# A change to a kernel

A Trainium2 kernel in raw Bass. Each change is traced through the code before it is run; then its result is given, and at the end why.

## The inputs

The reference program's inputs, by name, type and shape:

~~~text
dense_ctx: float32 [512, 16]
ids: int32 [512, 40]
tbl_0: float32 [12500, 32]
tbl_1: float32 [1000, 32]
tbl_2: float32 [12500, 32]
tbl_3: float32 [1000, 32]
tbl_4: float32 [12500, 32]
tbl_5: float32 [1000, 32]
tbl_6: float32 [1250, 32]
tbl_7: float32 [12500, 32]
tbl_8: float32 [1250, 32]
tbl_9: float32 [1000, 32]
tbl_10: float32 [1250, 32]
tbl_11: float32 [125000, 32]
tbl_12: float32 [12500, 32]
tbl_13: float32 [1250, 32]
tbl_14: float32 [125000, 32]
tbl_15: float32 [12500, 32]
tbl_16: float32 [12500, 32]
tbl_17: float32 [1000, 32]
tbl_18: float32 [1250, 32]
tbl_19: float32 [1000, 32]
tbl_20: float32 [12500, 32]
tbl_21: float32 [1000, 32]
tbl_22: float32 [12500, 32]
tbl_23: float32 [1000, 32]
tbl_24: float32 [1000, 32]
tbl_25: float32 [1250, 32]
tbl_26: float32 [12500, 32]
tbl_27: float32 [1250, 32]
tbl_28: float32 [1250, 32]
tbl_29: float32 [1000, 32]
tbl_30: float32 [125000, 32]
tbl_31: float32 [125000, 32]
tbl_32: float32 [12500, 32]
tbl_33: float32 [12500, 32]
tbl_34: float32 [1250, 32]
tbl_35: float32 [125000, 32]
tbl_36: float32 [125000, 32]
tbl_37: float32 [1250, 32]
tbl_38: float32 [1000, 32]
tbl_39: float32 [1250, 32]
W_top1: float32 [796, 512]
b_top1: float32 [512]
W_top2: float32 [512, 256]
b_top2: float32 [256]
W_top3: float32 [256, 1]
L0_rec_bilinear_matrices: float32 [780, 32, 32]
~~~

## The kernel

This version passes the check below.

~~~python
from contextlib import ExitStack
import numpy as np
import concourse.bass as bass
from concourse import mybir
F32 = mybir.dt.float32
I32 = mybir.dt.int32
I16 = mybir.dt.int16
U16 = mybir.dt.uint16
U8 = mybir.dt.uint8
BF16 = mybir.dt.bfloat16
ALU = mybir.AluOpType
ACT = mybir.ActivationFunctionType
P = 128
BATCH, FIELDS, DIM, DENSE = 512, 40, 32, 16
BT = BATCH // P
G = P // DIM
GROUPS = FIELDS // G
COUPLES = GROUPS // 2
SPLIT = (3, 0)
UNITS = GROUPS * GROUPS // 2 - 1
PER_BLOCK = DIM // G
BLOCKS = -(-UNITS // PER_BLOCK)
FIRST_UNITS = UNITS - (BLOCKS - 1) * PER_BLOCK
N1, N2 = 512, 256
M1, M2 = N1 // P, N2 // P
FIELD = [
    [1, 3, 5, 9], [17, 19, 21, 23], [0, 2, 4, 7], [6, 8, 10, 13], [12, 15, 16, 20],
    [18, 25, 27, 28], [22, 26, 32, 33], [11, 14, 30, 31], [35, 36, 24, 29], [38, 34, 37, 39],
]
HOT_POS = [0, 1, 3, 5]
HOT_ROWS = [8, 8, 10, 10]
HOTS = len(HOT_POS)
MAX_ROWS = max(HOT_ROWS)
ROUND = [(o, r) for o in range(HOTS) for r in range(HOT_ROWS[o])]
GATHER_POS = [t for t in range(GROUPS) if t not in HOT_POS]
GATHERS = len(GATHER_POS)
CHUNKS = BATCH // DIM
UNIT = []
for c in range(COUPLES):
    UNIT += [(t, u) for t in (2 * c, 2 * c + 1) for u in range(2 * c) if (t, u) != SPLIT]
    UNIT += [(2 * c, 2 * c), (2 * c + 1, 2 * c + 1)]
FREE_ROW = [1, 0, 1, 2, 3]
STARS = [
    [None, "a0 a2 a3 b0", "a0 a3 b0 b1", "a0 b0 b1 b2", "a0 b1 b2 b3", "a0 a1 b2 b3", "a0 a1 a2 b3", "a0 a1 a2 a3"],
    ["a1 a2 a3 b0", None, "a1 a3 b0 b1", "a1 b0 b1 b2", "a1 b1 b2 b3", "a0 a1 b2 b3", "a0 a1 a2 b3", "a0 a1 a2 a3"],
    ["a1 a2 a3 b0", "a2 a3 b0 b1", None, "a2 b0 b1 b2", "a2 b1 b2 b3", "a0 a2 b2 b3", "a0 a1 a2 b3", "a0 a1 a2 a3"],
    ["a3 b0 b1 b2", "a0 a3 b0 b1", "a0 a1 a3 b0", None, "a3 b1 b2 b3", "a2 a3 b2 b3", "a1 a2 a3 b3", "a0 a1 a2 a3"],
]
MIX_RING = 2
def leaves(g, s):
    star = STARS[FREE_ROW[g // 2]][G * (g % 2) + s]
    return star and [(g - g % 2 + "ab".index(v[0]), int(v[1])) for v in star.split()]
def mix_row(g, s):
    free = FREE_ROW[g // 2]
    return s - (s > free) if g % 2 == 0 else s
def mix_slot(g, s):
    return GROUPS + 3 * (g % (2 * MIX_RING)) + mix_row(g, s)
def partner(t, u, s):
    if t != u:
        return t
    if t % 2 == 0 and s == FREE_ROW[t // 2]:
        return SPLIT[0] if t > 0 else t
    if t % 2 == 1 and s == G - 1:
        return t ^ 1
    return mix_slot(t, s)
def moving(t, u, s):
    return SPLIT[1] if t == u and 0 < t and t % 2 == 0 and s == FREE_ROW[t // 2] else u
def place(t, u, s):
    return s ^ int(partner(t, u, s & ~1) > partner(t, u, s | 1))
def mix_pieces(g):
    pieces = []
    for s in range(G):
        if leaves(g, s) is None or (g % 2 == 1 and s == G - 1):
            continue
        for jj, (source, q) in enumerate(leaves(g, s)):
            if jj > 0 and pieces[-1][2] == source and pieces[-1][3] + pieces[-1][4] == q:
                pieces[-1][4] += 1
            else:
                pieces.append([mix_slot(g, s), jj, source, q, 1])
    return pieces
HEAD_AFTER = 2
W1_EARLY = 5
Y_SLOTS = 3
PROD_UNITS = 4
LAG = 2
WARM = 14
HOT_RING = 6
UPPER_LEAD = 2
BY_SCALAR = {14: 0, 33: 1}
ONES_RING = 2
EARLY_UNIT = {31: 0, 35: 1}
PIECE_RING = 2
HOT_BANK = [(0, 1), (2, 3), (4, 5), (6, 7)]
MAT_CHUNKS = [2, 2, 4, 4, 6, 6, 8, 8, 9]
MAT0 = [sum(MAT_CHUNKS[:c]) for c in range(len(MAT_CHUNKS) + 1)]
SEL_COLS = DIM - G
LATE_BLOCK = BLOCKS - 2
LATE_PARTS = (2, 3)
L1_HALF = BATCH // 2
L1_STEP = [(b, m) for b in range(BLOCKS - 1) for m in range(M1) if b < LATE_BLOCK or m not in LATE_PARTS]
LATE_SLOT = [(2 * UNITS - 3 + n) % Y_SLOTS for n in range(Y_SLOTS)]
LATE_BANK = [2 * LATE_SLOT[1], 2 * LATE_SLOT[1] + 1, 2 * LATE_SLOT[0], 2 * LATE_SLOT[0] + 1]
LATE_READ = [2 * UNITS - 1, 2 * UNITS - 1, 2 * UNITS - 2, 2 * UNITS - 2]
L2_BANK = [2 * LATE_SLOT[2], 2 * LATE_SLOT[2] + 1]
QUARTERS = 4
AFTER = {
    "l1": list(range(5, UNITS)),
    "turn": [2, 7, 17, 23, 31, 39],
}
def place_of(k):
    if k < FIRST_UNITS:
        return 0, k
    b, r = divmod(k - FIRST_UNITS, PER_BLOCK)
    return b + 1, r
def last_unit(b):
    return FIRST_UNITS + b * PER_BLOCK - 1
def schedule():
    steps = []
    for k in range(UNITS + LAG):
        if k < UNITS:
            steps.append(("unit", k))
        if k >= LAG:
            steps.append(("sum", k - LAG))
            b, r = place_of(k - LAG)
            if k - LAG == last_unit(b):
                steps.append(("z", b))
        steps += [("l1", n) for n, after in enumerate(AFTER["l1"]) if after == k]
    return steps
def picked(o):
    return sum(HOT_ROWS[:o + 1])
def first_round(o):
    return sum(HOT_ROWS[:o])
def bass_dlrm_tower(nc, ids, rows, hot_ids, numbers, negatives, hot_tables, dense, mats, w1, b1, w2, b2, w3, select, out):
    steps = schedule()
    def x_there(engine, t):
        if t in HOT_POS:
            engine.wait_ge(x_out, 2 * HOT_POS.index(t) + 2)
        else:
            engine.wait_ge(turned, GATHER_POS.index(t) + 1)
    vector_rounds = [j for j in range(len(ROUND)) if j not in BY_SCALAR]
    scalar_rounds = [j for j in range(len(ROUND)) if j in BY_SCALAR]
    with ExitStack() as ctx:
        def sb(name, shape, dt=F32):
            return ctx.enter_context(nc.sbuf_tensor(name, shape, dt))
        def ps(name, shape, dt=F32):
            return ctx.enter_context(nc.psum_tensor(name, shape, dt))
        def sem(name):
            return ctx.enter_context(nc.semaphore(name))
        ids_sb = sb("ids_sb", [P, 2, GATHERS * CHUNKS], I32)
        row = sb("row", [P, GATHERS * CHUNKS], I32)
        x_rows = sb("x_rows", [P, GATHERS, CHUNKS, DIM])
        xt = sb("xt", [P, GROUPS + 3 * 2 * MIX_RING, BATCH])
        m_sb = sb("m_sb", [P, UNITS, P])
        prod = sb("prod", [P, PROD_UNITS, G, BATCH])
        z_t = sb("z_t", [P, BLOCKS, BATCH])
        y = sb("y", [P, P])
        w2_sb = sb("w2_sb", [P, M1, N2])
        w3_sb = sb("w3_sb", [P, M2, DIM])
        b1_sb = sb("b1_sb", [P, M1])
        b2_sb = sb("b2_sb", [P, M2])
        sel = sb("sel", [P, SEL_COLS + DIM])
        hot_id = sb("hot_id", [P, HOTS, G * BATCH], I16)
        number = sb("number", [P, HOTS, MAX_ROWS])
        negative = sb("negative", [P, len(BY_SCALAR) + 1])
        hot = sb("hot", [P, HOT_RING, G, BATCH], BF16)
        table = sb("table", [P, HOTS, G, MAX_ROWS * DIM])
        plane = sb("plane", [P, PIECE_RING, 2, G, MAX_ROWS * DIM], BF16)
        layer_cols = hot_id[:].rearrange("p o c -> p (o c)").bitcast(F32)
        h1 = layer_cols[:, 0:M1 * BATCH].rearrange("p (m b) -> p m b", m=M1)
        h2 = layer_cols[:, M1 * BATCH:(M1 + M2) * BATCH].rearrange("p (c b) -> p c b", c=M2)
        weight_cols = table[:].rearrange("p o f c -> p (o f c)")
        w1_sb = weight_cols[:, 0:BLOCKS * N1].rearrange("p (b n) -> p b n", b=BLOCKS)
        hot_cols = hot[:].rearrange("p n f c -> p (n f c)").bitcast(F32)
        plane_cols = plane[:].rearrange("p n s f c -> p (n s f c)").bitcast(F32)
        row_cols = x_rows[:].rearrange("p g c d -> p (g c d)")
        part_sb = [None, hot_cols[:, 0:M1 * BATCH], hot_cols[:, M1 * BATCH:2 * M1 * BATCH], plane_cols[:, 0:M1 * BATCH],
                   row_cols[:, 0:M1 * BATCH], row_cols[:, M1 * BATCH:(M1 + 2) * BATCH]]
        part_free = [None, None, None, None, 4, 6]
        def ones(j):
            if j in BY_SCALAR:
                n = 2 * (scalar_rounds.index(j) % ONES_RING)
                return z_t[:, 1 + n:3 + n, :].rearrange("p b c -> p (b c)").bitcast(BF16).rearrange(
                    "p (f c) -> p f c", f=G)
            return hot[:, vector_rounds.index(j) % HOT_RING, :, :]
        def upper(words):
            return words.bitcast(BF16).rearrange("p f (c two) -> p f c two", two=2)[:, :, :, 1]
        def low_byte(words, n):
            return words.bitcast(U8).rearrange("p f (c four) -> p f c four", four=4)[:, :, :, n]
        def halves(words, dt):
            return words.bitcast(dt).rearrange("p (b two) -> p b two", two=2)
        y_ps = ps("y_ps", [P, 2 * Y_SLOTS, BATCH])
        z_ps = ps("z_ps", [P, BATCH])
        t_ps = ps("t_ps", [P, BATCH])
        def hot_bank(o, which):
            n = HOT_BANK[o][which]
            return y_ps[:, n, :] if n < 2 * Y_SLOTS else (z_ps[:] if n == 2 * Y_SLOTS else t_ps[:])
        ids_in = sem("ids_in")
        cleared = sem("cleared")
        ones_half = sem("ones_half")
        ones_done = sem("ones_done")
        row_done = sem("row_done")
        number_in = sem("number_in")
        negative_in = sem("negative_in")
        hot_id_in = [sem(f"hot_id_in{o}") for o in range(HOTS)]
        table_in = [sem(f"table_in{o}") for o in range(HOTS)]
        sel_in = sem("sel_in")
        w1_in = sem("w1_in")
        w1_rest_in = sem("w1_rest_in")
        head_in = sem("head_in")
        gathered = [sem(f"gathered{g}") for g in range(GATHERS)]
        mats_in = [sem(f"mats_in{c}") for c in range(len(MAT_CHUNKS))]
        plane_done = [sem(f"plane_done{o}") for o in range(HOTS)]
        hot_done = sem("hot_done")
        hot_used = sem("hot_used")
        turned = sem("turned")
        mixed = [sem(f"mixed{g}") for g in range(GROUPS)]
        part_done = sem("part_done")
        joined = sem("joined")
        x_out = sem("x_out")
        t_out = sem("t_out")
        y_done = sem("y_done")
        prod_done = sem("prod_done")
        sum_done = sem("sum_done")
        z_out = sem("z_out")
        dense_there = sem("dense_there")
        z_last = sem("z_last")
        l1_done = sem("l1_done")
        l1_added = sem("l1_added")
        l1_out = sem("l1_out")
        l2_done = sem("l2_done")
        l2_out = sem("l2_out")
        l3_done = sem("l3_done")
        y_out = sem("y_out")
        stored = sem("stored")
        block = ctx.enter_context(nc.Block())
        @block.gpsimd
        def _(pool):
            pool.wait_ge(ids_in, 16)
            nc.gpsimd.tensor_tensor(row[:], ids_sb[:, 0, :], ids_sb[:, 1, :], ALU.add).then_inc(row_done, 1)
            pool.wait_ge(row_done, 1)
            for g in range(GATHERS):
                for c in range(CHUNKS):
                    n = g * CHUNKS + c
                    pool.indirect_dma_start(out=x_rows[:, g, c, :], out_offset=None, in_=rows,
                                            in_offset=bass.IndirectOffsetOnAxis(ap=row[:, n:n + 1], axis=0)
                                            ).then_inc(gathered[g], 16)
            for n, (b, m) in enumerate(L1_STEP):
                if b > 0:
                    pool.wait_ge(t_out, n + 1)
                    if b > 1:
                        pool.wait_ge(joined, L1_STEP.index((b - 1, m)) - M1 + 1)
                    nc.gpsimd.tensor_tensor(h1[:, m, :], part_sb[b][:, m * BATCH:(m + 1) * BATCH], h1[:, m, :],
                                            ALU.add).then_inc(joined, 1)
        @block.sync
        def _(sp):
            def load_mats(c):
                sp.dma_start(m_sb[:, MAT0[c]:MAT0[c + 1], :], mats[:, MAT0[c]:MAT0[c + 1], :]).then_inc(mats_in[c], 16)
            def load_hot_ids(o):
                sp.dma_start(hot_id[:, o, :], hot_ids[:, o, :]).then_inc(hot_id_in[o], 16)
            def load_tables(o):
                cols = slice(0, HOT_ROWS[o] * DIM)
                sp.dma_start(table[:, o, :, cols], hot_tables[:, o, :, cols]).then_inc(table_in[o], 16)
            sp.dma_start(ids_sb[:], ids).then_inc(ids_in, 16)
            load_hot_ids(0)
            load_tables(0)
            load_hot_ids(1)
            load_tables(1)
            load_hot_ids(2)
            load_tables(2)
            load_hot_ids(3)
            load_tables(3)
            for c in range(len(MAT_CHUNKS)):
                load_mats(c)
            sp.dma_start(b1_sb[:], b1).then_inc(head_in, 16)
            sp.dma_start(b2_sb[:], b2).then_inc(head_in, 16)
            sp.dma_start(w3_sb[:], w3).then_inc(head_in, 16)
            for g in range(GROUPS):
                if g == HEAD_AFTER:
                    sp.dma_start(w1_sb[:, 0:W1_EARLY, :], w1[:, 0:W1_EARLY, :]).then_inc(w1_in, 16)
                    sp.wait_ge(hot_used, len(ROUND))
                    sp.dma_start(w1_sb[:, W1_EARLY:, :], w1[:, W1_EARLY:, :]).then_inc(w1_rest_in, 16)
                    sp.dma_start(w2_sb[:], w2).then_inc(head_in, 16)
                if g >= 2 * MIX_RING:
                    sp.wait_ge(prod_done, 2 * UNIT.index((g - 2 * MIX_RING, g - 2 * MIX_RING)) + 2)
                x_there(sp, g)
                x_there(sp, g ^ 1)
                for slot, jj, source, q, n in mix_pieces(g):
                    sp.dma_start(xt[jj * DIM:(jj + n) * DIM, slot, :],
                                 xt[q * DIM:(q + n) * DIM, source, :]).then_inc(mixed[g], 16)
            sp.wait_ge(y_out, 1)
            sp.dma_start(out.rearrange("(q b) o -> q (b o)", q=QUARTERS), y[0:P:DIM, :]).then_inc(stored, 16)
            sp.wait_ge(stored, 16)
        @block.scalar
        def _(act):
            act.dma_start(number[:], numbers).then_inc(number_in, 16)
            act.dma_start(negative[:], negatives).then_inc(negative_in, 16)
            act.dma_start(sel[:], select).then_inc(sel_in, 16)
            def make_planes(o):
                pieces = 2 if o == 0 else 1
                n = HOT_ROWS[o] * DIM // pieces
                act.wait_ge(table_in[o], 16)
                if o >= PIECE_RING:
                    act.wait_ge(hot_used, picked(o - PIECE_RING))
                for piece in range(pieces):
                    cols = slice(piece * n, (piece + 1) * n)
                    for byte in (1, 0):
                        nc.scalar.activation(plane[:, o % PIECE_RING, byte, :, cols], low_byte(table[:, o, :, :], byte)[:, :, cols],
                                             ACT.Copy, scale=256.0 if byte else 1.0).then_inc(plane_done[o], 1)
            def make_ones(j):
                o, r = ROUND[j]
                n = scalar_rounds.index(j)
                act.wait_ge(hot_id_in[o], 16)
                act.wait_ge(negative_in, 16)
                columns = ones(j).rearrange("p f b -> p (f b)")
                nc.scalar.activation(columns, hot_id[:, o, :], ACT.Abs, bias=negative[:, n:n + 1]).then_inc(ones_half, 1)
                act.wait_ge(ones_half, n + 1)
                nc.scalar.activation(columns, columns, ACT.Relu, bias=negative[:, len(BY_SCALAR):],
                                     scale=-1.0).then_inc(ones_done, 1)
            def rebuild(o):
                words = xt[:, HOT_POS[o], :]
                act.wait_ge(hot_used, picked(o))
                nc.scalar.activation(halves(words, BF16)[:, :, 1], hot_bank(o, 0), ACT.Copy).then_inc(x_out, 1)
                nc.scalar.activation(halves(words, U16)[:, :, 0], hot_bank(o, 1), ACT.Copy).then_inc(x_out, 1)
            make_planes(0)
            make_planes(1)
            make_ones(scalar_rounds[0])
            rebuild(0)
            make_planes(2)
            rebuild(1)
            make_planes(3)
            make_ones(scalar_rounds[1])
            rebuild(2)
            rebuild(3)
            for what, k in steps:
                if what == "l1" and k % 2 == 1:
                    b, m = L1_STEP[k // 2]
                    act.wait_ge(part_done, k // 2 + 1)
                    if b == 0:
                        if m == 0:
                            act.wait_ge(head_in, 16 * 4)
                        nc.scalar.activation(h1[:, m, :], t_ps[:], ACT.Identity, bias=b1_sb[:, m:m + 1]).then_inc(t_out, 1)
                    else:
                        if m == 0 and part_free[b]:
                            act.wait_ge(turned, part_free[b])
                        nc.scalar.activation(part_sb[b][:, m * BATCH:(m + 1) * BATCH], t_ps[:], ACT.Copy).then_inc(t_out, 1)
                if what == "z" and k < BLOCKS - 1:
                    act.wait_ge(sum_done, last_unit(k) + 1)
                    nc.scalar.activation(z_t[:, k, :], z_ps[:], ACT.Copy).then_inc(z_out, 1)
                    if k == 0:
                        act.wait_ge(z_out, 1)
                        for q in range(G):
                            act.dma_start(z_t[(q + 1) * DIM - G:(q + 1) * DIM, 0, :],
                                          dense[q * G:(q + 1) * G, :]).then_inc(dense_there, 16)
            for m in range(M1):
                act.wait_ge(l1_added, m + 1)
                nc.scalar.activation(h1[:, m, :], h1[:, m, :], ACT.Relu).then_inc(l1_out, 1)
            for c in range(M2):
                act.wait_ge(l2_done, c + 1)
                nc.scalar.activation(h2[:, c, :], y_ps[:, L2_BANK[c], :], ACT.Relu,
                                     bias=b2_sb[:, c:c + 1]).then_inc(l2_out, 1)
            act.wait_ge(l3_done, 1)
            nc.scalar.activation(y[:], t_ps[:, 0:P], ACT.Copy).then_inc(y_out, 1)
        @block.vector
        def _(dve):
            nc.vector.memset(prod[:, 0, 0, :], 0.0).then_inc(cleared, 1)
            dve.wait_ge(number_in, 16)
            for k in range(len(ROUND)):
                o, r = ROUND[k]
                if r == 0:
                    dve.wait_ge(hot_id_in[o], 16)
                if k not in BY_SCALAR:
                    n = vector_rounds.index(k)
                    if n >= HOT_RING:
                        dve.wait_ge(hot_used, vector_rounds[n - HOT_RING] + 1)
                    nc.vector.tensor_scalar(ones(k).rearrange("p f b -> p (f b)"), hot_id[:, o, :],
                                            number[:, o, r:r + 1], None, ALU.is_equal).then_inc(hot_done, 1)
            for k in range(UNITS):
                for g in [g for g, before in enumerate(AFTER["turn"]) if before == k]:
                    t = GATHER_POS[g]
                    dve.wait_ge(gathered[g], 16 * CHUNKS)
                    nc.vector.transpose(xt[:, t, :], x_rows[:, g, :, :].rearrange("p c d -> p (c d)")).then_inc(turned, 1)
                t, u = UNIT[k]
                if u != t and all(v == w or v != t for v, w in UNIT[:k]):
                    x_there(dve, t)
                if u == t:
                    dve.wait_ge(mixed[t], 16 * len(mix_pieces(t)))
                    x_there(dve, t ^ 1)
                    pairs = [sorted(partner(t, u, s) for s in (2 * half, 2 * half + 1)) for half in range(2)]
                    partners = [xt[:, low:high + 1:high - low, :] for low, high in pairs]
                else:
                    partners = [xt[:, t, :].unsqueeze(1).to_broadcast([P, 2, BATCH])] * 2
                for half in range(2):
                    slot = (2 * k + half) % Y_SLOTS
                    dve.wait_ge(y_done, 2 * k + half + 1)
                    if half == 0 and k >= PROD_UNITS:
                        dve.wait_ge(sum_done, k - PROD_UNITS + 1)
                    nc.vector.tensor_tensor(prod[:, k % PROD_UNITS, 2 * half:2 * half + 2, :],
                                            y_ps[:, 2 * slot:2 * slot + 2, :], partners[half],
                                            ALU.mult).then_inc(prod_done, 1)
            dve.wait_ge(sum_done, UNITS)
            nc.vector.tensor_copy(z_t[:, BLOCKS - 1, :], z_ps[:]).then_inc(z_last, 1)
            for m in range(M1):
                dve.wait_ge(joined, L1_STEP.index((LATE_BLOCK - (m in LATE_PARTS), m)) - M1 + 1)
                dve.wait_ge(l1_done, m + 1)
                nc.vector.tensor_tensor(h1[:, m, :], y_ps[:, LATE_BANK[m], :], h1[:, m, :], ALU.add).then_inc(l1_added, 1)
        @block.tensor
        def _(pe):
            chunks_seen = 0
            def by_columns(bank, weights, columns, start, stop):
                for q in range(G):
                    last = nc.tensor.matmul(bank[q * DIM:(q + 1) * DIM, :], weights[:, q * DIM:(q + 1) * DIM], columns,
                                            start=start, stop=stop, skip_group_check=True)
                return last
            def late_blocks():
                for m in LATE_PARTS:
                    pe.wait_ge(prod_done, LATE_READ[m])
                    by_columns(y_ps[:, LATE_BANK[m], :], w1_sb[:, LATE_BLOCK, m * P:(m + 1) * P], z_t[:, LATE_BLOCK, :],
                               True, False)
            def first_steps(k):
                nonlocal chunks_seen
                t, u = UNIT[k]
                if MAT0[chunks_seen] <= k:
                    pe.wait_ge(mats_in[chunks_seen], 16)
                    chunks_seen += 1
                if all(w != u for _, w in UNIT[:k]):
                    x_there(pe, u)
                for s in range(G):
                    half = 2 * k + s // 2
                    slot = half % Y_SLOTS
                    if s % 2 == 0 and half >= Y_SLOTS:
                        pe.wait_ge(prod_done, half - Y_SLOTS + 1)
                    elif s % 2 == 0:
                        pe.wait_ge(x_out, 2 * half + 2)
                    rows = slice(s * DIM, (s + 1) * DIM)
                    last = nc.tensor.matmul(y_ps[:, 2 * slot + place(t, u, s) % 2, :], m_sb[rows, k, :], xt[rows, moving(t, u, s), :],
                                            start=True, stop=True)
                    if s % 2 == 1:
                        last.then_inc(y_done, 1)
            pe.wait_ge(cleared, 1)
            zeros = prod[:, 0, 0, :].bitcast(BF16)
            for _ in range(WARM):
                nc.tensor.matmul(y_ps[:, 0, :], zeros[:, BATCH:BATCH + P], zeros[:, 0:BATCH], start=True, stop=True)
            def pick(j, piece, bank, first, last):
                o, r = ROUND[j]
                for f in range(G):
                    done = nc.tensor.matmul(bank[f * DIM:(f + 1) * DIM, :], piece[:, f, r * DIM:(r + 1) * DIM], ones(j)[:, f, :],
                                            start=first, stop=last, skip_group_check=True)
                return done
            for j in range(len(ROUND) + UPPER_LEAD):
                if j in EARLY_UNIT:
                    first_steps(EARLY_UNIT[j])
                if j < len(ROUND):
                    o, r = ROUND[j]
                    if j in BY_SCALAR:
                        pe.wait_ge(ones_done, scalar_rounds.index(j) + 1)
                    else:
                        pe.wait_ge(hot_done, vector_rounds.index(j) + 1)
                    if r == 0:
                        pe.wait_ge(table_in[o], 16)
                    pick(j, upper(table[:, o, :, :]), hot_bank(o, 0), r == 0, r == HOT_ROWS[o] - 1)
                if j >= UPPER_LEAD:
                    o, r = ROUND[j - UPPER_LEAD]
                    if r == 0:
                        pe.wait_ge(plane_done[o], 2)
                    if o == 0 and r == HOT_ROWS[0] // 2:
                        pe.wait_ge(plane_done[o], 4)
                    pick(j - UPPER_LEAD, plane[:, o % PIECE_RING, 1, :, :], hot_bank(o, 1), r == 0, False)
                    pick(j - UPPER_LEAD, plane[:, o % PIECE_RING, 0, :, :], hot_bank(o, 1), False,
                         r == HOT_ROWS[o] - 1).then_inc(hot_used, 1)
            for what, k in steps:
                if what == "l1":
                    n, half = divmod(k, 2)
                    b, m = L1_STEP[n]
                    if half == 0:
                        if n == 0:
                            pe.wait_ge(w1_in, 16)
                            pe.wait_ge(x_out, 2 * HOTS)
                            pe.wait_ge(dense_there, 16 * G)
                        else:
                            pe.wait_ge(t_out, n)
                        if (b, m) == (W1_EARLY, 0):
                            pe.wait_ge(w1_rest_in, 16)
                        pe.wait_ge(z_out, b + 1)
                    part = slice(half * L1_HALF, (half + 1) * L1_HALF)
                    last = by_columns(t_ps[:, part], w1_sb[:, b, m * P:(m + 1) * P], z_t[:, b, part], True, True)
                    if half == 1:
                        last.then_inc(part_done, 1)
                if what == "unit":
                    if k not in EARLY_UNIT.values():
                        first_steps(k)
                if what == "sum":
                    b, r = place_of(k)
                    first = r == 0
                    if k == 0:
                        pe.wait_ge(sel_in, 16)
                        pe.wait_ge(x_out, 2 * HOTS)
                    if r == 0 and b >= 1:
                        pe.wait_ge(z_out, b)
                    pe.wait_ge(prod_done, 2 * k + 2)
                    window = sel[:, SEL_COLS - G * r:SEL_COLS - G * r + DIM]
                    for s in range(G):
                        last = nc.tensor.matmul(z_ps[s * DIM:(s + 1) * DIM, :], window, prod[:, k % PROD_UNITS, place(*UNIT[k], s), :],
                                                start=first, stop=(k == last_unit(b)), skip_group_check=True)
                    last.then_inc(sum_done, 1)
            late_blocks()
            pe.wait_ge(z_last, 1)
            for m in range(M1):
                pe.wait_ge(prod_done, LATE_READ[m])
                by_columns(y_ps[:, LATE_BANK[m], :], w1_sb[:, BLOCKS - 1, m * P:(m + 1) * P],
                           z_t[:, BLOCKS - 1, :], m not in LATE_PARTS, True).then_inc(l1_done, 1)
            for m in range(M1):
                pe.wait_ge(l1_out, m + 1)
                for c in range(M2):
                    last = by_columns(y_ps[:, L2_BANK[c], :], w2_sb[:, m, c * P:(c + 1) * P], h1[:, m, :],
                                      m == 0, m == M1 - 1)
                    if m == M1 - 1:
                        last.then_inc(l2_done, 1)
            pe.wait_ge(t_out, len(L1_STEP))
            for c in range(M2):
                pe.wait_ge(l2_out, c + 1)
                for q in range(QUARTERS):
                    last = nc.tensor.matmul(t_ps[q * DIM:(q + 1) * DIM, 0:P], w3_sb[:, c, :], h2[:, c, q * P:(q + 1) * P],
                                            start=(c == 0), stop=(c == M2 - 1), skip_group_check=True)
            last.then_inc(l3_done, 1)
def pair_index(i, j):
    return i * FIELDS - i * (i + 1) // 2 + j - i - 1
def kernel(**inputs):
    import concourse.bacc as bacc
    from concourse.bass_utils import run_bass_kernel_spmd
    a = {k: np.asarray(v) for k, v in inputs.items()}
    pairs = a["L0_rec_bilinear_matrices"]
    w_top1 = a["W_top1"]
    mats = np.zeros((G, DIM, UNITS, G, DIM), pairs.dtype)
    w1 = np.zeros((BLOCKS, P, N1), w_top1.dtype)
    for k, (t, u) in enumerate(UNIT):
        b, r = place_of(k)
        for s in range(G):
            v, row = moving(t, u, s), partner(t, u, s)
            if t != u or v != u:
                ends = [(row, jj) for jj in range(G)]
            else:
                ends = leaves(t, s) or []
            for jj, (w, q) in enumerate(ends):
                i, j = FIELD[v][s], FIELD[w][q]
                mats[s, :, k, jj, :] = pairs[pair_index(i, j)] if i < j else pairs[pair_index(j, i)].T
                w1[b, DIM * s + G * r + jj] = w_top1[pair_index(min(i, j), max(i, j))]
    for q in range(DENSE):
        w1[0, DIM * (q // G) + DIM - G + q % G] = w_top1[FIELDS * (FIELDS - 1) // 2 + q]
    w3 = np.zeros((P, M2, DIM), a["W_top3"].dtype)
    w3[:, :, 0] = a["W_top3"].reshape(M2, P).T
    select = np.zeros((P, SEL_COLS + DIM), np.float32)
    for p in range(P):
        select[p, SEL_COLS + p // DIM] = 1.0
    ids = np.ascontiguousarray(a["ids"])
    lower = ids.view(np.int16).reshape(BATCH, FIELDS, 2)[:, :, 0]
    gather_fields = [f for t in GATHER_POS for f in FIELD[t]]
    by_chunk = ids[:, gather_fields].reshape(CHUNKS, DIM, GATHERS, G)
    sizes = [len(a[f"tbl_{f}"]) for f in gather_fields]
    starts = np.array([sum(sizes[:n]) for n in range(len(sizes))], np.int32).reshape(GATHERS, G)
    first_rows = np.broadcast_to(starts.T[:, None, :, None], (G, DIM, GATHERS, CHUNKS))
    hot_fields = [f for p in HOT_POS for f in FIELD[p]]
    numbers = np.zeros((P, HOTS, MAX_ROWS), np.float32)
    for o in range(HOTS):
        n = HOT_ROWS[o]
        numbers[:, o, :n] = np.arange(P * n).reshape(P, n)
    negatives = np.ones((P, len(BY_SCALAR) + 1), np.float32)
    for n, j in enumerate(sorted(BY_SCALAR)):
        o, r = ROUND[j]
        negatives[:, n] = -(np.arange(P) * HOT_ROWS[o] + r)
    hot_tables = np.zeros((P, HOTS, G, MAX_ROWS, DIM), np.float32)
    for o, t in enumerate(HOT_POS):
        for f in range(G):
            rows = a[f"tbl_{FIELD[t][f]}"]
            padded = np.zeros((P * HOT_ROWS[o], DIM), rows.dtype)
            padded[:len(rows)] = rows
            hot_tables[:, o, f, :HOT_ROWS[o]] = padded.reshape(P, HOT_ROWS[o], DIM)
    arrays = {
        "ids": np.stack([by_chunk.transpose(3, 1, 2, 0), first_rows]).reshape(2, P, GATHERS * CHUNKS).transpose(1, 0, 2),
        "rows": np.concatenate([a[f"tbl_{f}"] for f in gather_fields]),
        "hot_ids": np.broadcast_to(lower[:, hot_fields].T.reshape(1, HOTS, G * BATCH), (P, HOTS, G * BATCH)),
        "numbers": numbers,
        "negatives": negatives,
        "hot_tables": hot_tables.reshape(P, HOTS, G, MAX_ROWS * DIM),
        "dense": a["dense_ctx"].T,
        "mats": mats.reshape(P, UNITS, P),
        "w1": w1.transpose(1, 0, 2),
        "b1": a["b_top1"].reshape(M1, P).T,
        "w2": a["W_top2"].reshape(M1, P, N2).transpose(1, 0, 2),
        "b2": a["b_top2"].reshape(M2, P).T,
        "w3": w3,
        "select": select,
    }
    arrays = {k: np.ascontiguousarray(v) for k, v in arrays.items()}
    nc = bacc.Bacc("TRN2", target_bir_lowering=False, num_devices=1)
    dram = {k: nc.dram_tensor(k, v.shape, mybir.dt.from_np(v.dtype), kind="ExternalInput").ap() for k, v in arrays.items()}
    out = nc.dram_tensor("out", (BATCH, 1), F32, kind="ExternalOutput").ap()
    bass_dlrm_tower(nc, out=out, **dram)
    r = run_bass_kernel_spmd(nc, [arrays], core_ids=[0])
    return r.results[0]["out"]
~~~

## The check

Each version is built for the chip and then run in the instruction-level simulator with its race detector on. The run must end, and the outputs must be finite and agree with the reference within bounds. A version can fail by a data race, a semaphore race, a deadlock, NaN or inf, wrong values, a read of memory that it has not written, or a refusal by the build. The simulator fills memory that was never written with NaN and refuses most reads of bytes that still belong to an earlier tile.

## Change 1, to the kernel above

~~~diff
--- before.py
+++ after.py
@@ -16,7 +16,7 @@
 G = P // DIM
 GROUPS = FIELDS // G
 COUPLES = GROUPS // 2
-SPLIT = (3, 0)
+SPLIT = (5, 0)
 UNITS = GROUPS * GROUPS // 2 - 1
 PER_BLOCK = DIM // G
 BLOCKS = -(-UNITS // PER_BLOCK)
@@ -79,6 +79,8 @@
                 pieces.append([mix_slot(g, s), jj, source, q, 1])
     return pieces
 HEAD_AFTER = 2
+REST_AFTER = 4
+MATS_EARLY = 4
 W1_EARLY = 5
 Y_SLOTS = 3
 PROD_UNITS = 4
@@ -88,7 +90,7 @@
 UPPER_LEAD = 2
 BY_SCALAR = {14: 0, 33: 1}
 ONES_RING = 2
-EARLY_UNIT = {31: 0, 35: 1}
+EARLY_UNIT = {31: 0, 34: 1}
 PIECE_RING = 2
 HOT_BANK = [(0, 1), (2, 3), (4, 5), (6, 7)]
 MAT_CHUNKS = [2, 2, 4, 4, 6, 6, 8, 8, 9]
@@ -105,7 +107,7 @@
 QUARTERS = 4
 AFTER = {
     "l1": list(range(5, UNITS)),
-    "turn": [2, 7, 17, 23, 31, 39],
+    "turn": [1, 8, 17, 23, 31, 39],
 }
 def place_of(k):
     if k < FIRST_UNITS:
@@ -207,6 +209,7 @@
         w1_in = sem("w1_in")
         w1_rest_in = sem("w1_rest_in")
         head_in = sem("head_in")
+        w2_in = sem("w2_in")
         gathered = [sem(f"gathered{g}") for g in range(GATHERS)]
         mats_in = [sem(f"mats_in{c}") for c in range(len(MAT_CHUNKS))]
         plane_done = [sem(f"plane_done{o}") for o in range(HOTS)]
@@ -269,7 +272,7 @@
             load_tables(2)
             load_hot_ids(3)
             load_tables(3)
-            for c in range(len(MAT_CHUNKS)):
+            for c in range(MATS_EARLY):
                 load_mats(c)
             sp.dma_start(b1_sb[:], b1).then_inc(head_in, 16)
             sp.dma_start(b2_sb[:], b2).then_inc(head_in, 16)
@@ -277,9 +280,12 @@
             for g in range(GROUPS):
                 if g == HEAD_AFTER:
                     sp.dma_start(w1_sb[:, 0:W1_EARLY, :], w1[:, 0:W1_EARLY, :]).then_inc(w1_in, 16)
+                if g == REST_AFTER:
+                    for c in range(MATS_EARLY, len(MAT_CHUNKS)):
+                        load_mats(c)
                     sp.wait_ge(hot_used, len(ROUND))
                     sp.dma_start(w1_sb[:, W1_EARLY:, :], w1[:, W1_EARLY:, :]).then_inc(w1_rest_in, 16)
-                    sp.dma_start(w2_sb[:], w2).then_inc(head_in, 16)
+                    sp.dma_start(w2_sb[:], w2).then_inc(w2_in, 16)
                 if g >= 2 * MIX_RING:
                     sp.wait_ge(prod_done, 2 * UNIT.index((g - 2 * MIX_RING, g - 2 * MIX_RING)) + 2)
                 x_there(sp, g)
@@ -337,7 +343,7 @@
                     act.wait_ge(part_done, k // 2 + 1)
                     if b == 0:
                         if m == 0:
-                            act.wait_ge(head_in, 16 * 4)
+                            act.wait_ge(head_in, 16 * 3)
                         nc.scalar.activation(h1[:, m, :], t_ps[:], ACT.Identity, bias=b1_sb[:, m:m + 1]).then_inc(t_out, 1)
                     else:
                         if m == 0 and part_free[b]:
@@ -385,6 +391,8 @@
                 if u == t:
                     dve.wait_ge(mixed[t], 16 * len(mix_pieces(t)))
                     x_there(dve, t ^ 1)
+                    if t % 2 == 0 and t > 0:
+                        x_there(dve, SPLIT[0])
                     pairs = [sorted(partner(t, u, s) for s in (2 * half, 2 * half + 1)) for half in range(2)]
                     partners = [xt[:, low:high + 1:high - low, :] for low, high in pairs]
                 else:
@@ -508,6 +516,7 @@
                 pe.wait_ge(prod_done, LATE_READ[m])
                 by_columns(y_ps[:, LATE_BANK[m], :], w1_sb[:, BLOCKS - 1, m * P:(m + 1) * P],
                            z_t[:, BLOCKS - 1, :], m not in LATE_PARTS, True).then_inc(l1_done, 1)
+            pe.wait_ge(w2_in, 16)
             for m in range(M1):
                 pe.wait_ge(l1_out, m + 1)
                 for c in range(M2):
~~~

### Trace

1. The diff, in order.
- `SPLIT` goes from (3, 0) to (5, 0): reorders `UNIT`, and alters `partner`, host `mats` and `w1`.
- `REST_AFTER = 4` and `MATS_EARLY = 4` are new constants.
- `EARLY_UNIT`: unit 1 moves from round 35 to 34 in the PE pick loop.
- `AFTER["turn"]`: first two entries go from 2, 7 to 1, 8.
- New semaphore `w2_in`. The sync queue loads mats chunks 0..3 early and 4..8 at g = 4, with the `hot_used` wait, the rest of w1, and w2.
- ACT waits `head_in` for 48 instead of 64.
- DVE gains `x_there(dve, SPLIT[0])` at even diagonals with t > 0.
- PE gains a wait on `w2_in` before layer 2.

2. `UNIT` by hand. c=0 gives k=0 (0,0), 1 (1,1). c=1 gives 2 (2,0), 3 (2,1), 4 (3,0), 5 (3,1), 6 (2,2), 7 (3,3). c=2 gives 8..11 (4,0..3), 12..14 (5,1..3), 15 (4,4), 16 (5,5). c=3 gives 17..22, 23..28, 29 (6,6), 30 (7,7). c=4 gives 31..38, 39..46, 47 (8,8), 48 (9,9). There are 49, so `UNITS`, `BLOCKS` = 7 and the l1 schedule keep their sizes.

3. Are the pairs of groups 5 and 0 all still computed? `partner` returns 5 at s = `FREE_ROW[t // 2]` for t = 2, 4, 6, 8, which is s = 0, 1, 2, 3, and `moving` returns 0 there. Each of group 0's four rows appears once. The host takes `ends = [(row, jj) ...]` with row 5, through the same two functions, so weights follow. Pair (3,0) is now the ordinary unit 4. Coverage is complete.

4. Do the partner slices pick the right slots?
- t=2: s=0 is 5 and s=1 is slot 16, so `xt[:, 5:17:11, :]` gives 5, 16; the other half is 17, 18.
- t=4: slots 10 and 5, sorted (5, 10), and `place` swaps s=0 and s=1.
- t=6: half 1 is (5, 18), slice 5:19:13.
- t=8: half 1 is 12 and 5, swapped.

PE's bank and the sum's prod slot both come from `place`, so swaps agree. xt has 22 slots, so bounds hold. The two s of a half still land in different banks of the slot.

5. Who writes xt slot 5 before the DVE reads it at k=6? Group 5 is `HOT_POS[3]`, so `x_there` waits `x_out >= 8`, which rebuild(3) reaches after its second write. The existing `x_there(dve, t ^ 1)` at t=2 covers only group 3 (`x_out >= 6`). The added line covers the read itself. Can that wait block forever? rebuild(3) needs `hot_used >= 36`, posted at j=37 of PE's pick loop, which does not need DVE's unit 6. No cycle.

6. Does the transposed x arrive in time? The turns run at the top of k = 1, 8, 17, 23, 31, 39. First DVE use of group 2 is k=2, group 4 at k=8, 6 at 17, 7 at 23, 8 at 31, 9 at 39; each turn comes no later. PE first moves group 2 at k=6 and group 4 at k=15, waiting on `turned`. At k=1 DVE waits `gathered[0]`, whose Pool DMAs depend only on `ids_in`. `part_free` 4 and 6 are met by the turns at the top of k=23 and k=39, while ACT asks around k=38 and k=46. Closed.

7. Can unit 1 at j=34 stall the pick loop for good? Its half 2 waits `x_out >= 6`: rebuild(2) needs `hot_used >= 26`, posted at j=27. ACT's preceding make_planes(3) needs 16, and make_ones(33) needs only loads and its own `ones_half`. Half 3 waits `prod_done >= 1`, which is DVE's unit 0, after all DVE rounds. Round 35 is n=33, waiting for `hot_used >= vector_rounds[27] + 1` = 29, posted at j=30. Unit 0 needs `mixed[0]`, whose sync DMAs wait `x_out >= 4` only, and `y_done >= 1` from j=31. Before j=34 PE has posted 32. All are satisfied without j=34.

8. Are the banks safe there? Half 2 uses banks 4, 5, read out by rebuild(2); half 3 uses banks 0, 1, read by the product that posts `prod_done` 1. The open pick groups are o=3 in `z_ps` and `t_ps`, so `start=True` does not reach them: the Trainium skill's PSUM page limits the clearing to the one bank and the quadrants written.

9. The sync queue. At g=2 w1's first five blocks go to table columns 0..2559, which are o = 0 and 1; g=1 already waited `x_out >= 4`, hence `hot_used >= 16`, so picks of rounds 0..15 are done, and ACT made those planes before. At g=3 it waits `turned >= 1` and `x_out >= 6`. At g=4 it issues chunks 4..8, waits `hot_used` 36, then sends the rest of w1 (columns 2560..3583, o=2) and w2. Does PE need a late chunk while sync waits on PE? `MAT0[4]` = 12, so unit 12 is first. Sync reaches g=4 with DVE at k=1 and ACT past rebuild(2), both independent of unit 12. The `prod_done` ring wait comes after the loads.

10. Ring reuse. g=4..9 wait for products 2, 4, 14, 16, 32, 34 (units 0, 1, 6, 7, 15, 16). g=6 and g=7 wait turned 4 (k=23), needed at k=29; g=8 and g=9 wait turned 6 (k=39), needed at k=47. Nothing waits on its own consumer. Mix DMAs for g=2, 3 no longer follow `hot_used` 36, but their slots 16..21 have no earlier user, and their sources are waited for.

11. Head loads. `head_in` now gets b1, b2, w3: 48 exactly, the full count, so the skill's DMA page's condition that only the full count means all data landed is kept. PE's read of w3 follows `l2_out`, posted by ACT after that wait. w2 has one DMA on `w2_in`, and PE waits 16 before its first read. `(W1_EARLY, 0)` still waits `w1_rest_in`, first read at k=45.

12. Weighing: no fault stands. The riskiest new access is DVE's read of xt slot 5 at k=6, closed by `x_there(dve, SPLIT[0])`; next is PE's stall at j=34, closed by the counts in step 7. The forecast is that the version runs to the end with right values.

Verdict before the run: it passes the check (chance of passing: 92 in 100).

### Result

The version passed the check. It also gave the right result on a Trainium2 chip.

## Why change 1 passed

A near version deadlocked:

~~~text
DeadlockException: Deadlock detected!
simulate(): machine quiescent with 47 timeline(s) still parked — deadlock:
  core 0 I-1477: parked on SemWait { wait: SyncWait { sync_type: semaphore, id: 157, ant_name: Some("prod_done"), wait_mode: sem_ge_imm, wait_value: Some(1), wait_reg: None }, receive_overhead_ns: 29 }
  core 0 I-344: parked on SemWai
~~~

From that version to this one:

~~~diff
--- before.py
+++ after.py
@@ -108,5 +108,5 @@
 AFTER = {
     "l1": list(range(5, UNITS)),
-    "turn": [2, 8, 17, 23, 31, 39],
+    "turn": [1, 8, 17, 23, 31, 39],
 }
 def place_of(k):
@@ -392,5 +392,6 @@
                     dve.wait_ge(mixed[t], 16 * len(mix_pieces(t)))
                     x_there(dve, t ^ 1)
-                    x_there(dve, SPLIT[0])
+                    if t % 2 == 0 and t > 0:
+                        x_there(dve, SPLIT[0])
                     pairs = [sorted(partner(t, u, s) for s in (2 * half, 2 * half + 1)) for half in range(2)]
                     partners = [xt[:, low:high + 1:high - low, :] for low, high in pairs]
~~~

The easiest place to break was the added DVE wait on `SPLIT[0]`, group 5, which means `x_out` at least 8. Unit 6 reads that group, because `partner` gives slot 5 for t = 2, s = 0. The existing `x_there(dve, t ^ 1)` there asks only for 6; without the added wait, the order would rest on PE's wait for `x_out` 8 before sum 0, which reaches DVE through its waits for `y_done` from unit 3 on and for `sum_done` from unit 4 on.

The same wait at unit 0 closes a cycle. PE takes unit 1 at round 34, and its half 3 waits for `prod_done` 1, unit 0's first product. `x_out` 8 comes from `rebuild(3)`, which needs `hot_used` 36, posted at j = 37, after that stall. The line `if t % 2 == 0 and t > 0:` keeps unit 0 free of it.

The near version has the bare `x_there(dve, SPLIT[0])` on every diagonal. Its message shows a wait on `prod_done` for 1. In the printed code only unit 1's half 3 asks for that value, so I-1477 is likely a PE matmul of that unit. The excerpt does not name DVE's side. Moving the first turn from 2 to 1 does not touch this cycle.

The rule comes from the code: a wait must not need an increment that its own engine's later work releases. The chip run also gave the right result.

The trace in hindsight. The forecast was right. Steps 5 and 7 decide it together. Step 5 shows that unit 6 needs `x_out` 8 and that `hot_used` 36 arrives at j = 37. Step 7 shows that the stall at j = 34 needs only `x_out` 6 and `prod_done` 1 from unit 0, whose conditions are met with 32 picks posted. Step 7 lists what unit 0 waits for but does not say that `t > 0` is what keeps the new wait off it; step 1 records that condition. The result settles the open doubts about the stall at j = 34, the later mats chunks and the 48 on `head_in`.

To carry over. When a wait is added inside a loop over units, check it at the first trip as well as at the trip that needs it: here the first product must not wait for rounds that PE issues only after that product.
